# A change to a kernel

A Trainium2 kernel in raw Bass. Each change is traced through the code before it is run; then its result is given, and at the end why.

## The inputs

From the reference program:

~~~python
kernel_name = 'mk_perceiver_d1_seqx_r2_b5b8dc'
~~~

The reference program's inputs, by name, type and shape:

~~~text
x: float32 [2, 128, 2048]
ctx_4096: float32 [2, 2048, 2048]
L0_xattn_x1_scale: float32 [1]
L0_xattn_x1_zp: float32 [1]
L0_xattn_x2_scale: float32 [1]
L0_xattn_x2_zp: float32 [1]
L0_attn_Wq: float32 [2048, 2048]
L0_attn_Wkv: float32 [2048, 128]
L0_attn_Wo: float32 [2048, 2048]
L0_ffn_qweight: int32 [256, 2048]
L0_ffn_qzeros: int32 [16, 256]
L0_ffn_scales: float32 [16, 2048]
L0_ffn_bias: float32 [2048]
~~~

## The kernel

This version passes the check below. Parts that the changes do not touch are left out, as marked.

~~~python
import numpy as np
import concourse.bass as bass
from concourse import mybir
from contextlib import ExitStack
F32 = mybir.dt.float32
F32R = mybir.dt.float32r
BF16 = mybir.dt.bfloat16
U8 = mybir.dt.uint8
U16 = mybir.dt.uint16
I32 = mybir.dt.int32
ALU = mybir.AluOpType
ACT = mybir.ActivationFunctionType
AXX = mybir.AxisListType.X
P = 128
B = 2
D = 2048
KT = D // P
CH = 512
NCH = D // CH
HEADS = 32
DH = D // HEADS
GRP = 4
PAIRS = KT // GRP
UNITS = B * GRP
EPS = 1e-5
QSHIFT = 128.0
MASKED = -3.0e38
RAW = 2
SPLIT = 4
Q8 = 4
AHEAD = SPLIT
BITS = 4
GROUPSIZE = 128
QROWS = D * BITS // 32
HALVES = QROWS // P
PACK = 32 // BITS
PER_GROUP = GROUPSIZE // PACK
CTX_TILES = B * KT
GROUPS = D // GROUPSIZE
NPAIR = KT // 2
CBLK = 32
W_KV, W_Q, W_O, W_F, W_END = 0, 1, 1 + KT, 1 + 2 * KT, 1 + 3 * KT
POOL_UPPER = (W_O + 2, W_O + 3)
POOL_LOWER = (W_KV, W_O + 2, W_O + 3, W_F, W_F + 1, W_F + 2)
def slopes():
    start = 2.0 ** (-2.0 ** (-(np.log2(HEADS) - 3)))
    return [float(np.float32(start ** (i + 1))) for i in range(HEADS)]
def gemm_order(first, last):
    runs = [range(first)] + [[k] for k in range(first, KT - last)] + [range(KT - last, KT)]
    return [(k, b) for run in runs for b in range(B) for k in run]
def perceiver(nc, x, ctx_in, s1, z1, s2, z2, wq, wkv, wo, qweight, qzeros, scales, bias, out):
# ... lines 52 to 55 left out
    with ExitStack() as ec:
        def sb(name, shape, dt):
            return ec.enter_context(nc.sbuf_tensor(name, shape, dt))
        def sem(name):
            return ec.enter_context(nc.semaphore(name))
        resid = sb("resid", [P, B, D], F32)
        work = sb("work", [P, B, D], F32)
        xt_hi = sb("xt_hi", [P, KT, B * P], F32R)
        xt_lo = sb("xt_lo", [P, KT, B * P], F32R)
        raw = sb("raw", [P, RAW, D], F32)
        w_hi = sb("w_hi", [P, SPLIT, D], F32R)
        with nc.sbuf_tensor("ctx_raw", [P, Q8, D], F32) as ctx_raw:
            pass
        w_lo = sb("w_lo", [P, SPLIT, D], F32R)
        arena = sb("arena", [P, 3 * D], F32)
        alibi = sb("alibi", [P, GRP, 2, PAIRS, P], F32)
        with nc.sbuf_tensor("qt", [P, B, KT, P], F32) as qt:
            pass
        corr = sb("corr", [P, D], F32)
        corr_r = sb("corr_r", [P, D], F32R)
        kv_t = sb("kv_t", [P, B * P], F32)
        k_t = sb("k_t", [P, B * P], F32)
        v_rows = sb("v_rows", [P, B, DH], F32)
# ... lines 79 to 103 left out
        group_of = sb("group_of", [P, HALVES, P], F32R)
        rsum = sb("rsum", [P, B * P], F32R)
        part_lo = sb("part_lo", [P, 2], F32)
        one_row = sb("one_row", [P, 1], F32)
        q8 = arena[:, 0:D].bitcast(U8).rearrange("p (s n) -> p s n", s=4)
        q16 = arena[:, D:2 * D].bitcast(BF16).rearrange("p (s n) -> p s n", s=2)
        at = arena[:, 2 * D:3 * D].bitcast(BF16).rearrange("p (k m) -> p k m", k=KT)
        prob = arena[:, 0:D].rearrange("p (s n) -> p s n", s=2)
        prob_t = arena[:, D:2 * D].rearrange("p (s n) -> p s n", s=2)
        packed = arena[:, 0:2 * D].bitcast(I32).rearrange("p (h n) -> p h n", h=HALVES)
        scale_hi = arena[:, 2 * D:3 * D].bitcast(BF16).rearrange("p (h n) -> p h n", h=HALVES)
        a8 = qt[:, 0].rearrange("p k m -> p (k m)").bitcast(U8)
        a16 = qt[:, 1].rearrange("p k m -> p (k m)").bitcast(BF16).rearrange("p (b n) -> p b n", b=B)
        sel = qt[:, 0, KT // 2:KT // 2 + NCH, :]
        corr_z = qt[:, 1].rearrange("p k m -> p (k m)")
        zraw = kv_t[:].bitcast(I32)
        rsum_t = k_t[:].bitcast(F32R)
        rtmp = kv_t[:]
        scale = alibi[:].rearrange("p g a t k -> p (g a t k)").rearrange("p (h n) -> p h n", h=HALVES)
        alibi_flat = alibi[:].rearrange("p g a t k -> p g a (t k)")
        bank = ec.enter_context(nc.psum_tensor("bank", [P, 8, CH], F32))
        x_loaded = [sem(f"x_loaded{b}") for b in range(B)]
        prm_loaded = sem("prm_loaded")
        wkv_loaded = sem("wkv_loaded")
        ctx_loaded = [sem(f"ctx_loaded{s}") for s in range(Q8)]
        raw_loaded = [sem(f"raw_loaded{s}") for s in range(RAW)]
        packed_loaded = sem("packed_loaded")
        scales_loaded = sem("scales_loaded")
        corr_loaded = sem("corr_loaded")
        bias_loaded = sem("bias_loaded")
        k_dup = sem("k_dup")
        stored = sem("stored")
        idents_set = sem("idents_set")
        eps_set = sem("eps_set")
        pool_step = sem("pool_step")
        alibi_set = sem("alibi_set")
        dve_step = sem("dve_step")
        prm_set = sem("prm_set")
# ... lines 142 to 152 left out
        ctx_mm = sem("ctx_mm")
# ... lines 154 to 167 left out
        gemm_done = sem("gemm_done")
        kv_out = sem("kv_out")
        vt_done = sem("vt_done")
        v_out = sem("v_out")
        q_out = sem("q_out")
        qt_done = sem("qt_done")
        qt_out = sem("qt_out")
        score_done = sem("score_done")
        score_out = sem("score_out")
        mx_set = sem("mx_set")
        exp_done = sem("exp_done")
        prob_set = sem("prob_set")
        pt_done = sem("pt_done")
# ... lines 181 to 198 left out
        def raw_slot(w):
            return w % RAW
        def raw_arrivals(w):
            return 16 * ((w - W_Q) // RAW + 1)
        COLSUM_BANK = (4, 3)
        AT_BANK = 6
        def tr_bank(n, g):
            return g % 3 if n == 0 else 4 * (n % B) + g
        def nibble_slot(m):
            return work[:, 1, :] if m == 0 else raw[:, m % RAW, :]
        def nibble_values(m, e):
            return nibble_slot(m).bitcast(BF16).rearrange("p (n e) -> p n e", e=2)[:, :, e]
        def product_done(engine, stage, b):
            if b == 0:
                engine.wait_ge(gemm_done, stage + 1)
            else:
                engine.wait_ge(w_used, W_Q + KT * (stage + 1))
        def lower_part(engine, w):
            if w in POOL_LOWER:
                engine.wait_ge(pool_lo, POOL_LOWER.index(w) + 1)
            else:
                engine.wait_ge(split_lo, w + 1 - sum(v < w for v in POOL_LOWER))
        def upper_part(engine, w):
            engine.wait_ge(split_hi, w + 1 - sum(v < w for v in POOL_UPPER))
        @block.sync
        def _(sp):
            for i, p in enumerate((s1, z1, s2, z2)):
                sp.dma_start(prm[:, i:i + 1], p.unsqueeze(0).to_broadcast([P, 1])).then_inc(prm_loaded, 16)
            for s in range(Q8):
                sp.dma_start(ctx_raw[:, s, :], ctx_tiles[s]).then_inc(ctx_loaded[s], 16)
            sp.dma_start(resid[:, 1, :], x[1]).then_inc(x_loaded[1], 16)
            def ctx_groups(first, end):
                with sp.Fori(first, end) as g:
                    for s in range(Q8):
                        sp.wait_ge(ctx_q, g * Q8 + (s - Q8 + 1))
                        sp.dma_start(ctx_raw[:, s, :], ctx_tiles[g * Q8 + s]).then_inc(ctx_loaded[s], 16)
            ctx_groups(1, KT // Q8)
            sp.wait_ge(a8_set, 2)
            sp.dma_start(work[:, 1, :].rearrange("p (t n) -> p t n", t=KT), wkv_tile).then_inc(wkv_loaded, 16)
            ctx_groups(KT // Q8, CTX_TILES // Q8)
            for k in range(RAW):
                sp.dma_start(raw[:, raw_slot(W_Q + k), :], wq_tiles[k]).then_inc(raw_loaded[raw_slot(W_Q + k)], 16)
            def load_weight(tiles, base, k):
                lower_part(sp, base + k - RAW)
                s = raw_slot(base + k)
                sp.dma_start(raw[:, s, :], tiles[k]).then_inc(raw_loaded[s], 16)
            def weight_pairs(tiles, base, first, end):
                with sp.Fori(0, (end - first) // RAW) as g:
                    for i in range(RAW):
                        s = raw_slot(base + first + i)
                        sp.wait_ge(split_lo, g * RAW + (base + first + i - RAW))
                        sp.dma_start(raw[:, s, :], tiles[g * RAW + (first + i)]).then_inc(raw_loaded[s], 16)
            weight_pairs(wq_tiles, W_Q, 2, KT)
            sp.wait_ge(kv_out, 1)
            sp.dma_start(k_t[0:DH, :], kv_t[0:DH, :]).then_inc(k_dup, 16)
            sp.dma_start(k_t[DH:P, :], kv_t[0:DH, :]).then_inc(k_dup, 16)
            for k in range(6):
                load_weight(wo_tiles, W_O, k)
            sp.wait_ge(lo_out, 4 * 2 * B)
            sp.wait_ge(corr_zero, 1)
            for blk in range(3):
                r = slice(CBLK * blk, CBLK * blk + GROUPS)
                sp.dma_start(zraw[r, :], qzeros).then_inc(corr_loaded, 16)
                sp.dma_start(corr[r, :], scales).then_inc(corr_loaded, 16)
            for k in range(6, KT):
                load_weight(wo_tiles, W_O, k)
# ... lines 265 to 270 left out
                if k in (11, 13):
                    h = (k - 11) // 2
                    sp.dma_start(packed[:, h, :], qweight[h * P:(h + 1) * P, :]).then_inc(packed_loaded, 16)
            sp.wait_ge(corr_set, 1)
            for blk in range(2):
                sp.dma_start(corr[CBLK * blk + GROUPS:CBLK * blk + GROUPS + 1, :],
                             bias.unsqueeze(0)).then_inc(bias_loaded, 16)
            for b in range(B):
                for n in range(NCH):
                    sp.wait_ge(final_set, NCH * b + n + 1)
                    sp.dma_start(out[b, :, n * CH:(n + 1) * CH], work[:, b, n * CH:(n + 1) * CH]).then_inc(stored, 16)
            sp.wait_ge(stored, 16 * B * NCH)
        @block.gpsimd
        def _(pool):
            steps = [0]
            def link(ins):
                steps[0] += 1
                ins.then_inc(pool_step, 1)
                pool.wait_ge(pool_step, steps[0])
            link(nc.gpsimd.memset(ident[:], 0.0))
            nc.gpsimd.affine_select(out=ident[:], in_=ident[:], compare_op=ALU.not_equal, fill=1.0, base=0,
                                    pattern=[[-1, P]], channel_multiplier=1).then_inc(idents_set, 1)
            link(nc.gpsimd.memset(ident16[:], 0.0))
            nc.gpsimd.affine_select(out=ident16[:], in_=ident16[:], compare_op=ALU.not_equal, fill=1.0, base=0,
                                    pattern=[[-1, P]], channel_multiplier=1).then_inc(idents_set, 1)
            nc.gpsimd.memset(ones16[:], 1.0).then_inc(idents_set, 1)
            nc.gpsimd.memset(eps_col[:], EPS).then_inc(eps_set, 1)
            kq = kv_t[:, 0:P]
            link(nc.gpsimd.iota(kv_t[:, P:2 * P].bitcast(I32), pattern=[[1, P]], base=0, channel_multiplier=-1))
            link(nc.gpsimd.tensor_copy(kq, kv_t[:, P:2 * P].bitcast(I32)))
            sl = slopes()
            for h in range(HEADS):
                g, r = divmod(h, 2 * PAIRS)
                last = nc.gpsimd.tensor_scalar(alibi[:, g, r % 2, r // 2, :], kq, sl[h], None, ALU.mult)
            link(last)
            nc.gpsimd.affine_select(out=alibi[:].rearrange("p g a t k -> p (g a t) k"),
                                    in_=alibi[:].rearrange("p g a t k -> p (g a t) k"),
                                    compare_op=ALU.is_ge, fill=MASKED, base=0,
                                    pattern=[[0, HEADS], [-1, P]], channel_multiplier=1).then_inc(alibi_set, 1)
            wide = work[:, 1, 0:HALVES * P].rearrange("p (h c) -> p h c", h=HALVES)
            link(nc.gpsimd.memset(wide, 0.0))
            for h in range(HALVES):
                for blk in range(3):
# ... lines 314 to 318 left out
                    link(nc.gpsimd.affine_select(out=own, in_=own, compare_op=ALU.is_ge, fill=0.0,
                                                 base=PER_GROUP - 1, pattern=[[PER_GROUP, GROUPS // HALVES]],
                                                 channel_multiplier=-1))
            nc.gpsimd.tensor_copy(group_of[:], wide).then_inc(masks_set, 1)
            link(nc.gpsimd.memset(part_lo[:], 0.0))
            link(nc.gpsimd.memset(part_lo[CBLK:2 * CBLK, 0:1], -1.0))
            link(nc.gpsimd.memset(part_lo[2 * CBLK:3 * CBLK, 1:2], -1.0))
            link(nc.gpsimd.memset(one_row[:], 0.0))
            for blk in range(2):
                pool.wait_ge(masks_set, 1 + blk)
                nc.gpsimd.affine_select(out=one_row[:], in_=one_row[:], compare_op=ALU.not_equal, fill=1.0,
                                        base=-(CBLK * blk + GROUPS), pattern=[[0, 1]],
                                        channel_multiplier=1).then_inc(masks_set, 1)
            upper_part(pool, W_KV)
            pool.wait_ge(ctx_q, CTX_TILES)
            nc.gpsimd.tensor_tensor(w_lo[:, W_KV % SPLIT, :], work[:, 1, :],
                                    w_hi[:, W_KV % SPLIT, :].bitcast(F32), ALU.subtract).then_inc(pool_lo, 1)
            for w in POOL_UPPER:
                pool.wait_ge(raw_loaded[raw_slot(w)], raw_arrivals(w))
                pool.wait_ge(w_used, w - SPLIT + 1)
                nc.gpsimd.tensor_copy(w_hi[:, w % SPLIT, :], raw[:, raw_slot(w), :]).then_inc(pool_hi, 1)
                pool.wait_ge(pool_hi, POOL_UPPER.index(w) + 1)
                nc.gpsimd.tensor_tensor(w_lo[:, w % SPLIT, :], raw[:, raw_slot(w), :],
                                        w_hi[:, w % SPLIT, :].bitcast(F32), ALU.subtract).then_inc(pool_lo, 1)
            pool.wait_ge(lo_out, 4 * 2 * B)
            link(nc.gpsimd.memset(zraw.bitcast(F32), 0.0))
            nc.gpsimd.memset(corr[:], 0.0).then_inc(corr_zero, 1)
            pool.wait_ge(scale_set, HALVES)
            for w in POOL_LOWER[-3:]:
                m, e = divmod(w - W_F, 2)
                pool.wait_ge(d8_set, m + 1)
                pool.wait_ge(w_used, w - SPLIT + 1)
                nc.gpsimd.tensor_tensor(w_lo[:, w % SPLIT, :], nibble_values(m, e), scale[:, m // 4, :],
                                        ALU.mult).then_inc(pool_lo, 1)
        @block.scalar
        def _(act):
            def sqrt_of(n):
                b = n % B
                act.wait_ge(var_set, n + 1)
                nc.scalar.activation(sd[:, b:b + 1], var[:, b:b + 1], ACT.Sqrt).then_inc(sd_set, 1)
            def squares_of(n):
                b = n % B
                act.wait_ge(mean_set, n - 2)
                dump = bank[:, 4 * b:4 * b + 4, :].rearrange("p k n -> p (k n)")
                nc.scalar.activation(dump, resid[:, b, :], ACT.Square, bias=neg_mean[:, b:b + 1],
                                     accum_out=sq_sum[:, b:b + 1]).then_inc(sq_set, 1)
                act.wait_ge(sq_set, n - 2)
                nc.scalar.activation(sd[:, b:b + 1], sq_sum[:, b:b + 1], ACT.Sqrt, bias=eps_col[:],
                                     scale=1.0 / D).then_inc(sd_set, 1)
            def round_ctx(g, s):
                act.wait_ge(ctx_loaded[s], g * 16 + 16)
                nc.scalar.activation(q8[:, s], ctx_raw[:, s, :], ACT.Identity, bias=prm[:, 3:4],
                                     scale=inv[:, 2:3]).then_inc(ctx_q, 1)
            def quantise_rows(b):
                act.wait_ge(norm1, b + 1)
                nc.scalar.activation(a8[:, b * D:(b + 1) * D], work[:, b, :], ACT.Identity, bias=prm[:, 1:2],
                                     scale=inv[:, 0:1]).then_inc(a8_set, 1)
            def upper(n, g):
                b = n % B
                act.wait_ge(tr_done, 4 * (n if n < B else n - B) + g + 1)
                nc.scalar.activation(xt_hi[:, 4 * g:4 * g + 4, b * P:(b + 1) * P],
                                     bank[:, tr_bank(n, g), :].rearrange("p (t m) -> p t m", t=4),
                                     ACT.Copy).then_inc(hi_out, 1)
            def upper_w(w):
                if w == W_KV:
                    act.wait_ge(wkv_loaded, 16)
                else:
                    act.wait_ge(raw_loaded[raw_slot(w)], raw_arrivals(w))
                if w >= SPLIT:
                    act.wait_ge(w_used, w - SPLIT + 1)
                source = work[:, 1, :] if w == W_KV else raw[:, raw_slot(w), :]
                nc.scalar.activation(w_hi[:, w % SPLIT, :], source, ACT.Copy).then_inc(split_hi, 1)
# ... lines 391 to 394 left out
            def round_next(i):
                if i >= Q8:
                    act.wait_ge(ctx_c, i - Q8 + 1)
                round_ctx(i // Q8, i % Q8)
            for i in range(7):
# ... lines 400 to 403 left out
            with act.Fori(2, KT // Q8 + 1) as g:
                for s in range(Q8):
                    act.wait_ge(ctx_c, g * Q8 + (s - Q8 + 1))
                    round_ctx(g, s)
            sqrt_of(2)
# ... lines 409 to 413 left out
            with act.Fori(KT // Q8 + 2, CTX_TILES // Q8) as g:
                for s in range(Q8):
                    act.wait_ge(ctx_c, g * Q8 + (s - Q8 + 1))
                    round_ctx(g, s)
            act.wait_ge(eps_set, 1)
            upper_w(1)
            upper_w(2)
            squares_of(3)
            upper_w(3)
            for g in range(4):
                upper(1, g)
            for w in range(SPLIT, W_O):
                upper_w(w)
            def q_rows(b):
                product_done(act, 0, b)
                for n in range(NCH):
                    nc.scalar.activation(work[:, b, n * CH:(n + 1) * CH], bank[:, 4 * b + n, :],
                                         ACT.Copy).then_inc(q_out, 1)
            q_rows(0)
            upper_w(W_O)
            upper_w(W_O + 1)
            q_rows(1)
            def exps(u):
                act.wait_ge(mx_set, u + 1)
                for h in range(2 * PAIRS):
                    c = slice(h * P, (h + 1) * P)
                    ins = nc.scalar.activation(prob[:, u % 2, c], prob[:, u % 2, c], ACT.Exp,
                                               bias=neg_mx[:, u % 2, h:h + 1], accum_out=den[:, u % 2, h:h + 1])
                    if h % PAIRS == PAIRS - 1:
                        ins.then_inc(exp_done, 1)
            def probs_t_out(u):
                act.wait_ge(pt_done, 2 * u + 1)
                if u >= 2:
                    act.wait_ge(av_done, u - 1)
                nc.scalar.activation(prob_t[:, u % 2, 0:CH], bank[:, 4, :], ACT.Copy).then_inc(pt_out_act, 1)
            def heads_hi(u):
                b, g = divmod(u, GRP)
                act.wait_ge(av_done, u + 1)
                nc.scalar.activation(xt_hi[:, 4 * g:4 * g + 4, b * P:(b + 1) * P],
                                     bank[:, 6 + u % 2, :].rearrange("p (t m) -> p t m", t=4),
                                     ACT.Copy).then_inc(hi_out, 1)
            for u in range(UNITS):
                exps(u)
                if u >= 1:
                    probs_t_out(u - 1)
                if u >= 2:
                    heads_hi(u - 2)
            probs_t_out(UNITS - 1)
            heads_hi(UNITS - 2)
# ... lines 463 to 466 left out
            def less_eight(m):
                act.wait_ge(nib_set, m + 1)
                nc.scalar.activation(nibble_slot(m).bitcast(BF16), nibble_slot(m).bitcast(U16), ACT.Copy,
                                     bias=-8.0).then_inc(d8_set, 1)
            less_eight(0)
            upper_w(W_F - 1)
            act.wait_ge(bias_loaded, 16 * 2)
            nc.scalar.activation(corr_r[:], corr[:], ACT.Copy).then_inc(corr_hi, 1)
            less_eight(1)
            squares_of(4)
# ... lines 477 to 480 left out
            for g in range(4):
                upper(2 * B + 1, g)
            act.wait_ge(rs_done, 1)
            nc.scalar.activation(rsum_t, bank[:, 7, 0:B * P], ACT.Identity, bias=one_row[:]).then_inc(rs_set, 1)
            for m in range(3, NPAIR):
                less_eight(m)
        @block.vector
        def _(dve):
            steps = [0]
            def link(ins):
                steps[0] += 1
                ins.then_inc(dve_step, 1)
                dve.wait_ge(dve_step, steps[0])
            def moments(b):
                for c in range(NCH):
                    ins = nc.vector.bn_stats(stats[:, c, :], resid[:, b, c * CH:(c + 1) * CH])
                link(ins)
                link(nc.vector.bn_aggr(mv[:, b, :], stats[:].rearrange("p c s -> p (c s)")))
                nc.vector.tensor_scalar(var[:, b:b + 1], mv[:, b, 1:2], EPS, None, ALU.add).then_inc(var_set, 1)
            def mean_of(n):
                b = n % B
                link(nc.vector.reduce_sum(mv[:, b, 0:1], sums[:, b, :], AXX))
                link(nc.vector.tensor_scalar(mv[:, b, 0:1], mv[:, b, 0:1], 1.0 / D, None, ALU.mult))
                nc.vector.tensor_scalar(neg_mean[:, b:b + 1], mv[:, b, 0:1], -1.0, None,
                                        ALU.mult).then_inc(mean_set, 1)
            def variance_of(n):
                b = n % B
                dve.wait_ge(sq_set, n - 2)
                link(nc.vector.tensor_scalar(var[:, b:b + 1], sq_sum[:, b:b + 1], 1.0 / D, EPS, ALU.mult, ALU.add))
            def reciprocal_sd(n):
                b = n % B
                v, s0 = var[:, b:b + 1], sd[:, b:b + 1]
                dve.wait_ge(sd_set, n + 1)
                link(nc.vector.reciprocal(nt[:, 0:1], s0))
                link(nc.vector.tensor_tensor(nt[:, 1:2], v, nt[:, 0:1], ALU.mult))
                link(nc.vector.tensor_tensor(nt[:, 2:3], nt[:, 1:2], s0, ALU.add))
                link(nc.vector.tensor_scalar(nt[:, 3:4], nt[:, 2:3], 0.5, None, ALU.mult))
                link(nc.vector.reciprocal(rstd[:, b:b + 1], nt[:, 3:4]))
            def normalise(b):
                return nc.vector.tensor_scalar(work[:, b, :], resid[:, b, :], mv[:, b, 0:1], rstd[:, b:b + 1],
                                               ALU.subtract, ALU.mult)
            def remainder(n, g):
                b = n % B
                dve.wait_ge(hi_out, 4 * n + g + 1)
                nc.vector.tensor_tensor(xt_lo[:, 4 * g:4 * g + 4, b * P:(b + 1) * P],
                                        bank[:, tr_bank(n, g), :].rearrange("p (t m) -> p t m", t=4),
                                        xt_hi[:, 4 * g:4 * g + 4, b * P:(b + 1) * P].bitcast(F32),
                                        ALU.subtract).then_inc(lo_out, 1)
            def remainder_w(w):
                upper_part(dve, w)
                nc.vector.tensor_tensor(w_lo[:, w % SPLIT, :], raw[:, raw_slot(w), :],
                                        w_hi[:, w % SPLIT, :].bitcast(F32), ALU.subtract).then_inc(split_lo, 1)
# ... lines 533 to 544 left out
            def normalise_first(b):
                reciprocal_sd(b)
                if b == 1:
                    dve.wait_ge(masks_set, 1)
                normalise(b).then_inc(norm1, 1)
            def shift_first(b):
                dve.wait_ge(a8_set, b + 1)
                nc.vector.tensor_scalar(a16[:, b, :], a8[:, b * D:(b + 1) * D], -QSHIFT, None, ALU.add, ALU.add,
                                        accum_out=rowsum[:, b:b + 1]).then_inc(a16_set, 1)
                dve.wait_ge(a16_set, b + 1)
            def add_row_term(b):
                link(nc.vector.tensor_scalar(rowterm[:, b:b + 1], rowsum[:, b:b + 1], dif[:, 3:4], kdd[:],
                                             ALU.mult, ALU.add))
                link(nc.vector.tensor_scalar(rowterm[:, b:b + 1], rowterm[:, b:b + 1], ss[:], None, ALU.mult))
                link(nc.vector.tensor_scalar(resid[:, b, :], resid[:, b, :], rowterm[:, b:b + 1], None, ALU.add))
            def first_t_out(b):
                dve.wait_ge(at_done, b + 1)
                for h in range(2):
                    nc.vector.tensor_copy(at[:, 8 * h:8 * h + 8, b * P:(b + 1) * P],
                                          bank[:, AT_BANK + h, :].bitcast(BF16).rearrange("p (t m) -> p t m", t=8)
                                          ).then_inc(at_set, 1)
            def convert_ctx(s):
                nc.vector.tensor_scalar(q16[:, s % 2], q8[:, s], -QSHIFT, None, ALU.add).then_inc(ctx_c, 1)
            def colsums(b):
                dve.wait_ge(ctx_mm, KT * (b + 1))
                if b == 1:
                    dve.wait_ge(tr_done, 4)
                nc.vector.tensor_copy(work[:, 0, 0:CH], bank[:, COLSUM_BANK[b], :]).then_inc(colsum_out, 1)
            def first_residual(b):
                for n in range(NCH):
                    c = slice(n * CH, (n + 1) * CH)
                    dve.wait_ge(ctx_done, NCH * b + n + 1)
                    ins = nc.vector.scalar_tensor_tensor(out=resid[:, b, c], in0=bank[:, 4 * b + n, :], scalar=ss[:],
                                                         in1=resid[:, b, c], op0=ALU.mult, op1=ALU.add,
                                                         accum_out=sums[:, b, n:n + 1])
                ins.then_inc(epi1, 1)
                dve.wait_ge(epi1, b + 1)
# ... lines 582 to 587 left out
            def convert_next(i):
                dve.wait_ge(ctx_q, i + 1)
                if i >= 2:
                    dve.wait_ge(ctx_mm, i - 1)
                convert_ctx(i % Q8)
# ... lines 593 to 626 left out
            with dve.Fori(KT // Q8 + 2, CTX_TILES // Q8) as g:
                for s in range(Q8):
                    dve.wait_ge(ctx_q, g * Q8 + (s + 1))
                    dve.wait_ge(ctx_mm, g * Q8 + (s - 1))
                    convert_ctx(s)
            colsums(1)
# ... lines 633 to 644 left out
            dve.wait_ge(alibi_set, 1)
            nc.vector.tensor_copy(kv_t[:], bank[:, 7, 0:B * P]).then_inc(kv_out, 1)
            dve.wait_ge(vt_done, 1)
            nc.vector.tensor_copy(v_rows[:], bank[:, 7, B * P:B * P + B * DH].rearrange("p (b d) -> p b d", b=B)
                                  ).then_inc(v_out, 1)
            for w in range(SPLIT, W_O):
                remainder_w(w)
            def q_t_out(b):
                for g in range(4):
                    dve.wait_ge(qt_done, 4 * b + g + 1)
                    nc.vector.tensor_copy(qt[:, b, 4 * g:4 * g + 4, :],
                                          bank[:, 4 * b + g, :].rearrange("p (t m) -> p t m", t=4)).then_inc(qt_out, 1)
            def biased_scores(u):
                g = u % GRP
                dve.wait_ge(score_done, u + 1)
                if u >= 2:
                    dve.wait_ge(pt_done, 2 * (u - 1))
                for a in range(2):
                    ins = nc.vector.scalar_tensor_tensor(out=prob[:, u % 2, a * CH:(a + 1) * CH],
                                                         in0=bank[:, 2 * (u % 2) + a, :], scalar=DH ** -0.5,
                                                         in1=alibi_flat[:, g, a, :], op0=ALU.mult, op1=ALU.add)
                ins.then_inc(score_out, 1)
            def maxima(u):
                dve.wait_ge(score_out, u + 1)
                link(nc.vector.reduce_max(mx[:, u % 2, :], prob[:, u % 2].rearrange("p (h k) -> p h k", k=P), AXX))
                nc.vector.tensor_scalar(neg_mx[:, u % 2, :], mx[:, u % 2, :], -1.0, None, ALU.mult).then_inc(mx_set, 1)
            def over_sum(u):
                for a in range(2):
                    h = slice(a * PAIRS, (a + 1) * PAIRS)
                    dve.wait_ge(exp_done, 2 * u + a + 1)
                    link(nc.vector.reciprocal(rden[:, u % 2, h], den[:, u % 2, h]))
                    half = prob[:, u % 2, a * CH:(a + 1) * CH].rearrange("p (h k) -> p h k", k=P)
                    nc.vector.tensor_tensor(half, half, rden[:, u % 2, h].unsqueeze(2).to_broadcast([P, PAIRS, P]),
                                            ALU.mult).then_inc(prob_set, 1)
            def probs_t_out(u):
                dve.wait_ge(pt_done, 2 * u + 2)
                if u >= 2:
                    dve.wait_ge(av_done, u - 1)
                nc.vector.tensor_copy(prob_t[:, u % 2, CH:2 * CH], bank[:, 5, :]).then_inc(pt_out_dve, 1)
            def heads_lo(u):
                b, g = divmod(u, GRP)
                dve.wait_ge(hi_out, 4 * B + u + 1)
                nc.vector.tensor_tensor(xt_lo[:, 4 * g:4 * g + 4, b * P:(b + 1) * P],
                                        bank[:, 6 + u % 2, :].rearrange("p (t m) -> p t m", t=4),
                                        xt_hi[:, 4 * g:4 * g + 4, b * P:(b + 1) * P].bitcast(F32),
                                        ALU.subtract).then_inc(lo_out, 1)
            remainder_w(W_O)
            q_t_out(0)
            remainder_w(W_O + 1)
            biased_scores(0)
            maxima(0)
            q_t_out(1)
            for u in range(UNITS):
                if u + 1 < UNITS:
                    biased_scores(u + 1)
                if u >= 1:
                    probs_t_out(u - 1)
                if u + 1 < UNITS:
# ... lines 703 to 709 left out
            def nibbles(m):
                h, s = divmod(m, 4)
                dve.wait_ge(packed_loaded, 16 * (h + 1))
                if m >= 3:
                    lower_part(dve, W_F + 2 * (m - RAW))
                    lower_part(dve, W_F + 2 * (m - RAW) + 1)
                elif m >= 1:
                    lower_part(dve, W_F - 3 + m)
                nc.vector.tensor_scalar(nibble_slot(m).bitcast(I32), packed[:, h, :], BITS * s, 0x000F000F,
                                        ALU.logical_shift_right, ALU.bitwise_and).then_inc(nib_set, 1)
# ... lines 720 to 744 left out
            def ffn_upper(w):
                m, e = divmod(w - W_F, 2)
                dve.wait_ge(d8_set, m + 1)
                dve.wait_ge(w_used, w - SPLIT + 1)
                nc.vector.tensor_tensor(w_hi[:, w % SPLIT, :], nibble_values(m, e), scale_hi[:, m // 4, :],
                                        ALU.mult).then_inc(split_hi, 1)
            def ffn_lower(w):
                m, e = divmod(w - W_F, 2)
                nc.vector.tensor_tensor(w_lo[:, w % SPLIT, :], nibble_values(m, e), scale[:, m // 4, :],
                                        ALU.mult).then_inc(split_lo, 1)
            def second_residual(b):
                product_done(dve, 1, b)
                for n in range(NCH):
                    c = slice(n * CH, (n + 1) * CH)
                    ins = nc.vector.scalar_tensor_tensor(out=resid[:, b, c], in0=bank[:, 4 * b + n, :], scalar=1.0,
                                                         in1=resid[:, b, c], op0=ALU.mult, op1=ALU.add,
                                                         accum_out=sums[:, b, n:n + 1])
                ins.then_inc(resid2, 1)
                dve.wait_ge(resid2, b + 1)
# ... lines 764 to 805 left out
        def _(pe):
            mm = nc.tensor.matmul
            def first_transposes(b):
                pe.wait_ge(a16_set, b + 1)
                for k in range(KT):
                    ins = nc.tensor.transpose(bank[:, AT_BANK + k // 8, :].bitcast(BF16)[:, (k % 8) * P:(k % 8 + 1) * P],
                                              a16[:, b, k * P:(k + 1) * P], ident16[:])
                ins.then_inc(at_done, 1)
            def ctx_tile(b, k, slot, start, stop):
                for n in range(NCH):
                    mm(bank[:, 4 * b + n, :], at[:, k, b * P:(b + 1) * P], q16[:, slot, n * CH:(n + 1) * CH],
                       start=start, stop=False)
                if start and b == 1:
                    pe.wait_ge(epi1, 1)
                for n in range(NCH):
                    r = P // NCH * n
                    ins = mm(bank[r:r + P // NCH, COLSUM_BANK[b], :], ones16[:, 0:P // NCH],
                             q16[:, slot, n * CH:(n + 1) * CH], start=start, stop=stop)
                ins.then_inc(ctx_mm, 1)
            def ctx_pairs(b, first):
                with pe.Fori(first, KT - 1, 2) as k:
                    for s in range(2):
                        pe.wait_ge(ctx_c, k + (KT * b + 1 + s))
                        ctx_tile(b, k + s, (1 + s) % 2, False, False)
                pe.wait_ge(ctx_c, KT * (b + 1))
                ctx_tile(b, KT - 1, 1, False, True)
            def zero_point(b):
                pe.wait_ge(colsum_out, b + 1)
                for n in range(NCH):
                    mm(bank[:, 4 * b + n, :], sel[:, n, :], work[:, 0, 0:CH], start=False,
                       stop=True).then_inc(ctx_done, 1)
# ... lines 837 to 864 left out
            def keys_values():
                lower_part(pe, W_KV)
                pe.wait_ge(lo_out, 8)
                for k in range(KT):
                    c = slice(k * P, (k + 1) * P)
                    for left, right, first, last in ((w_hi, xt_hi, True, False), (w_hi, xt_lo, False, False),
                                                     (w_lo, xt_hi, False, True)):
                        ins = mm(bank[:, 7, 0:B * P], left[:, 0, c], right[:, k, :],
                                 start=first and k == 0, stop=last and k == KT - 1)
                ins.then_inc(w_used, 1)
            def q_transposes(b):
                pe.wait_ge(q_out, 4 * b + 4)
                for t in range(KT):
                    ins = nc.tensor.transpose(bank[:, 4 * b + t // 4, (t % 4) * P:(t % 4 + 1) * P],
                                              work[:, b, t * P:(t + 1) * P], ident[:])
                    if t % 4 == 3:
                        ins.then_inc(qt_done, 1)
            def value_rows():
                pe.wait_ge(kv_out, 1)
                for b in range(B):
                    ins = nc.tensor.transpose(bank[:, 7, B * P + b * DH:B * P + (b + 1) * DH],
                                              kv_t[DH:P, b * P:(b + 1) * P], ident[DH:P, DH:P])
                ins.then_inc(vt_done, 1)
# ... lines 888 to 915 left out
                lower_part(pe, W_Q + k)
                pe.wait_ge(lo_out, 4 * (b + 1))
                product(W_Q + k, k, b)
            def scores(u):
                b, g = divmod(u, GRP)
                if u == 0:
                    pe.wait_ge(qt_out, 4)
                    pe.wait_ge(k_dup, 32)
                if u == GRP:
                    pe.wait_ge(qt_out, 8)
                if u >= 2:
                    pe.wait_ge(score_out, u - 1)
                for t in range(PAIRS):
                    for a in range(2):
                        h = slice(a * DH, (a + 1) * DH)
                        ins = mm(bank[:, 2 * (u % 2) + a, t * P:(t + 1) * P], qt[h, b, PAIRS * g + t, :],
                                 k_t[h, b * P:(b + 1) * P], start=True, stop=True)
                ins.then_inc(score_done, 1)
            def probs_t(u):
                if u == 0:
                    pe.wait_ge(qt_out, 8)
                else:
                    pe.wait_ge(pt_out_act, u)
                    pe.wait_ge(pt_out_dve, u)
                for a in range(2):
                    pe.wait_ge(prob_set, 2 * u + a + 1)
                    for t in range(PAIRS):
                        h = a * PAIRS + t
                        ins = nc.tensor.transpose(bank[:, 4 + a, t * P:(t + 1) * P],
                                                  prob[:, u % 2, h * P:(h + 1) * P], ident[:])
                    ins.then_inc(pt_done, 1)
            def attend(u):
                b = u // GRP
                pe.wait_ge(pt_out_act, u + 1)
                pe.wait_ge(pt_out_dve, u + 1)
                if u >= 2:
                    pe.wait_ge(lo_out, 4 * B + u - 1)
                for a in range(2):
                    ins = mm(bank[a * DH:(a + 1) * DH, 6 + u % 2, :], v_rows[:, b, :],
                             prob_t[:, u % 2, a * CH:(a + 1) * CH], start=True, stop=True)
                ins.then_inc(av_done, 1)
            scores(0)
            scores(1)
            q_transposes(1)
            for u in range(UNITS):
                probs_t(u)
                if u + 2 < UNITS:
                    scores(u + 2)
                if u >= 1:
                    attend(u - 1)
            pe.wait_ge(score_out, UNITS)
            pe.wait_ge(lo_out, 4 * B + GRP)
            for k, b in gemm_order(AHEAD, AHEAD):
                if (k, b) == (1, 0):
                    attend(UNITS - 1)
# ... lines 971 to 976 left out
            def row_sums():
                pe.wait_ge(lo_out, 4 * 3 * B)
                for k in range(KT):
                    for part in (xt_hi, xt_lo):
                        ins = mm(bank[:, 7, 0:B * P], group_of[:, k // PACK, :], part[:, k, :],
                                 start=k == 0 and part is xt_hi, stop=k == KT - 1 and part is xt_lo)
                ins.then_inc(rs_done, 1)
# ... lines 984 to 1001 left out
_INS = ['x', 'ctx_4096', 'L0_xattn_x1_scale', 'L0_xattn_x1_zp', 'L0_xattn_x2_scale', 'L0_xattn_x2_zp',
        'L0_attn_Wq', 'L0_attn_Wkv', 'L0_attn_Wo', 'L0_ffn_qweight', 'L0_ffn_qzeros', 'L0_ffn_scales', 'L0_ffn_bias']
def kernel(**inputs):
# ... lines 1005 to 1010 left out
    for name in _INS:
        a = _np.ascontiguousarray(inputs[name])
        arrays[f"in_{name}"] = a
        args.append(nc.dram_tensor(f"in_{name}", a.shape, _mybir.dt.from_np(a.dtype), kind="ExternalInput").ap())
    args.append(nc.dram_tensor("out_x", (B, P, D), _mybir.dt.float32, kind="ExternalOutput").ap())
# ... lines 1016 to 1019 left out
~~~

## The check

Each version is built for the chip and then run in the instruction-level simulator with its race detector on. The run must end, and the outputs must be finite and agree with the reference within bounds. A version can fail by a data race, a semaphore race, a deadlock, NaN or inf, wrong values, a read of memory that it has not written, or a refusal by the build. The simulator fills memory that was never written with NaN and refuses most reads of bytes that still belong to an earlier tile.

## Change 1, to the kernel above

~~~diff
--- before.py
+++ after.py
@@ -59,6 +59,8 @@
         def sem(name):
             return ec.enter_context(nc.semaphore(name))
         resid = sb("resid", [P, B, D], F32)
+        with nc.sbuf_tensor("qt_lo", [P, B, KT, P], F32R) as qt_lo:
+            pass
         work = sb("work", [P, B, D], F32)
         xt_hi = sb("xt_hi", [P, KT, B * P], F32R)
         xt_lo = sb("xt_lo", [P, KT, B * P], F32R)
@@ -67,9 +69,14 @@
         with nc.sbuf_tensor("ctx_raw", [P, Q8, D], F32) as ctx_raw:
             pass
         w_lo = sb("w_lo", [P, SPLIT, D], F32R)
-        arena = sb("arena", [P, 3 * D], F32)
-        alibi = sb("alibi", [P, GRP, 2, PAIRS, P], F32)
-        with nc.sbuf_tensor("qt", [P, B, KT, P], F32) as qt:
+        arena = sb("arena", [P, 2 * D], F32)
+        with nc.sbuf_tensor("k_split", [P, 2, B, 2, P], F32R) as k_split:
+            pass
+        arena_end = sb("arena_end", [P, D], F32)
+        alibi = sb("alibi", [P, GRP, 2 * PAIRS, P], F32)
+        with nc.sbuf_tensor("early", [P, B, D], F32) as early:
+            pass
+        with nc.sbuf_tensor("qt_hi", [P, B, KT, P], F32R) as qt_hi:
             pass
         corr = sb("corr", [P, D], F32)
         corr_r = sb("corr_r", [P, D], F32R)
@@ -107,20 +114,20 @@
         one_row = sb("one_row", [P, 1], F32)
         q8 = arena[:, 0:D].bitcast(U8).rearrange("p (s n) -> p s n", s=4)
         q16 = arena[:, D:2 * D].bitcast(BF16).rearrange("p (s n) -> p s n", s=2)
-        at = arena[:, 2 * D:3 * D].bitcast(BF16).rearrange("p (k m) -> p k m", k=KT)
+        at = arena_end[:].bitcast(BF16).rearrange("p (k m) -> p k m", k=KT)
         prob = arena[:, 0:D].rearrange("p (s n) -> p s n", s=2)
         prob_t = arena[:, D:2 * D].rearrange("p (s n) -> p s n", s=2)
         packed = arena[:, 0:2 * D].bitcast(I32).rearrange("p (h n) -> p h n", h=HALVES)
-        scale_hi = arena[:, 2 * D:3 * D].bitcast(BF16).rearrange("p (h n) -> p h n", h=HALVES)
-        a8 = qt[:, 0].rearrange("p k m -> p (k m)").bitcast(U8)
-        a16 = qt[:, 1].rearrange("p k m -> p (k m)").bitcast(BF16).rearrange("p (b n) -> p b n", b=B)
-        sel = qt[:, 0, KT // 2:KT // 2 + NCH, :]
-        corr_z = qt[:, 1].rearrange("p k m -> p (k m)")
+        scale_hi = arena_end[:].bitcast(BF16).rearrange("p (h n) -> p h n", h=HALVES)
+        a8 = early[:, 0].bitcast(U8)
+        a16 = early[:, 1].bitcast(BF16).rearrange("p (b n) -> p b n", b=B)
+        sel = early[:, 0, D // 2:D // 2 + NCH * P].rearrange("p (n m) -> p n m", n=NCH)
+        corr_z = early[:, 1]
         zraw = kv_t[:].bitcast(I32)
         rsum_t = k_t[:].bitcast(F32R)
         rtmp = kv_t[:]
-        scale = alibi[:].rearrange("p g a t k -> p (g a t k)").rearrange("p (h n) -> p h n", h=HALVES)
-        alibi_flat = alibi[:].rearrange("p g a t k -> p g a (t k)")
+        scale = alibi[:].rearrange("p g h k -> p (g h k)").rearrange("p (h n) -> p h n", h=HALVES)
+        alibi_flat = alibi[:].rearrange("p g h k -> p g (h k)")
         bank = ec.enter_context(nc.psum_tensor("bank", [P, 8, CH], F32))
         x_loaded = [sem(f"x_loaded{b}") for b in range(B)]
         prm_loaded = sem("prm_loaded")
@@ -132,6 +139,9 @@
         corr_loaded = sem("corr_loaded")
         bias_loaded = sem("bias_loaded")
         k_dup = sem("k_dup")
+        k_zero = sem("k_zero")
+        k_hi_set = sem("k_hi_set")
+        k_lo_set = sem("k_lo_set")
         stored = sem("stored")
         idents_set = sem("idents_set")
         eps_set = sem("eps_set")
@@ -171,7 +181,8 @@
         v_out = sem("v_out")
         q_out = sem("q_out")
         qt_done = sem("qt_done")
-        qt_out = sem("qt_out")
+        qt_hi_out = sem("qt_hi_out")
+        qt_lo_out = sem("qt_lo_out")
         score_done = sem("score_done")
         score_out = sem("score_out")
         mx_set = sem("mx_set")
@@ -249,9 +260,6 @@
                         sp.wait_ge(split_lo, g * RAW + (base + first + i - RAW))
                         sp.dma_start(raw[:, s, :], tiles[g * RAW + (first + i)]).then_inc(raw_loaded[s], 16)
             weight_pairs(wq_tiles, W_Q, 2, KT)
-            sp.wait_ge(kv_out, 1)
-            sp.dma_start(k_t[0:DH, :], kv_t[0:DH, :]).then_inc(k_dup, 16)
-            sp.dma_start(k_t[DH:P, :], kv_t[0:DH, :]).then_inc(k_dup, 16)
             for k in range(6):
                 load_weight(wo_tiles, W_O, k)
             sp.wait_ge(lo_out, 4 * 2 * B)
@@ -301,10 +309,10 @@
             sl = slopes()
             for h in range(HEADS):
                 g, r = divmod(h, 2 * PAIRS)
-                last = nc.gpsimd.tensor_scalar(alibi[:, g, r % 2, r // 2, :], kq, sl[h], None, ALU.mult)
+                last = nc.gpsimd.tensor_scalar(alibi[:, g, r, :], kq, sl[h], None, ALU.mult)
             link(last)
-            nc.gpsimd.affine_select(out=alibi[:].rearrange("p g a t k -> p (g a t) k"),
-                                    in_=alibi[:].rearrange("p g a t k -> p (g a t) k"),
+            nc.gpsimd.affine_select(out=alibi[:].rearrange("p g h k -> p (g h) k"),
+                                    in_=alibi[:].rearrange("p g h k -> p (g h) k"),
                                     compare_op=ALU.is_ge, fill=MASKED, base=0,
                                     pattern=[[0, HEADS], [-1, P]], channel_multiplier=1).then_inc(alibi_set, 1)
             wide = work[:, 1, 0:HALVES * P].rearrange("p (h c) -> p h c", h=HALVES)
@@ -333,6 +341,8 @@
             pool.wait_ge(ctx_q, CTX_TILES)
             nc.gpsimd.tensor_tensor(w_lo[:, W_KV % SPLIT, :], work[:, 1, :],
                                     w_hi[:, W_KV % SPLIT, :].bitcast(F32), ALU.subtract).then_inc(pool_lo, 1)
+            pool.wait_ge(ctx_mm, CTX_TILES)
+            nc.gpsimd.memset(k_split[:].bitcast(F32), 0.0).then_inc(k_zero, 1)
             for w in POOL_UPPER:
                 pool.wait_ge(raw_loaded[raw_slot(w)], raw_arrivals(w))
                 pool.wait_ge(w_used, w - SPLIT + 1)
@@ -424,13 +434,31 @@
                 upper(1, g)
             for w in range(SPLIT, W_O):
                 upper_w(w)
+                if w == SPLIT + 1:
+                    act.wait_ge(kv_out, 1)
+                    for a in range(2):
+                        act.dma_start(k_t[a * DH:(a + 1) * DH, :], kv_t[0:DH, :]).then_inc(k_dup, 16)
+                if w == SPLIT + 4:
+                    act.wait_ge(k_dup, 2 * 16)
+                    act.wait_ge(k_zero, 1)
+                    for a in range(2):
+                        nc.scalar.activation(k_split[a * DH:(a + 1) * DH, 0, :, a, :],
+                                             k_t[a * DH:(a + 1) * DH, :].rearrange("p (b k) -> p b k", b=B),
+                                             ACT.Copy).then_inc(k_hi_set, 1)
             def q_rows(b):
                 product_done(act, 0, b)
                 for n in range(NCH):
                     nc.scalar.activation(work[:, b, n * CH:(n + 1) * CH], bank[:, 4 * b + n, :],
                                          ACT.Copy).then_inc(q_out, 1)
+            def q_t_hi(b):
+                for g in range(4):
+                    act.wait_ge(qt_done, 4 * b + g + 1)
+                    nc.scalar.activation(qt_hi[:, b, 4 * g:4 * g + 4, :],
+                                         bank[:, 4 * b + g, :].rearrange("p (t m) -> p t m", t=4),
+                                         ACT.Copy).then_inc(qt_hi_out, 1)
             q_rows(0)
             upper_w(W_O)
+            q_t_hi(0)
             upper_w(W_O + 1)
             q_rows(1)
             def exps(u):
@@ -453,6 +481,8 @@
                                      bank[:, 6 + u % 2, :].rearrange("p (t m) -> p t m", t=4),
                                      ACT.Copy).then_inc(hi_out, 1)
             for u in range(UNITS):
+                if u == 1:
+                    q_t_hi(1)
                 exps(u)
                 if u >= 1:
                     probs_t_out(u - 1)
@@ -649,11 +679,22 @@
                                   ).then_inc(v_out, 1)
             for w in range(SPLIT, W_O):
                 remainder_w(w)
-            def q_t_out(b):
+                if w == SPLIT + 4:
+                    dve.wait_ge(k_hi_set, 2)
+                    for a in range(2):
+                        half = slice(a * DH, (a + 1) * DH)
+                        nc.vector.tensor_tensor(k_split[half, 1, :, a, :],
+                                                k_t[half, :].rearrange("p (b k) -> p b k", b=B),
+                                                k_split[half, 0, :, a, :].bitcast(F32),
+                                                ALU.subtract).then_inc(k_lo_set, 1)
+            def q_t_lo(b):
+                dve.wait_ge(qt_done, 4 * b + 4)
                 for g in range(4):
-                    dve.wait_ge(qt_done, 4 * b + g + 1)
-                    nc.vector.tensor_copy(qt[:, b, 4 * g:4 * g + 4, :],
-                                          bank[:, 4 * b + g, :].rearrange("p (t m) -> p t m", t=4)).then_inc(qt_out, 1)
+                    dve.wait_ge(qt_hi_out, 4 * b + g + 1)
+                    nc.vector.tensor_tensor(qt_lo[:, b, 4 * g:4 * g + 4, :],
+                                            bank[:, 4 * b + g, :].rearrange("p (t m) -> p t m", t=4),
+                                            qt_hi[:, b, 4 * g:4 * g + 4, :].bitcast(F32),
+                                            ALU.subtract).then_inc(qt_lo_out, 1)
             def biased_scores(u):
                 g = u % GRP
                 dve.wait_ge(score_done, u + 1)
@@ -662,7 +703,7 @@
                 for a in range(2):
                     ins = nc.vector.scalar_tensor_tensor(out=prob[:, u % 2, a * CH:(a + 1) * CH],
                                                          in0=bank[:, 2 * (u % 2) + a, :], scalar=DH ** -0.5,
-                                                         in1=alibi_flat[:, g, a, :], op0=ALU.mult, op1=ALU.add)
+                                                         in1=alibi_flat[:, g, a * CH:(a + 1) * CH], op0=ALU.mult, op1=ALU.add)
                 ins.then_inc(score_out, 1)
             def maxima(u):
                 dve.wait_ge(score_out, u + 1)
@@ -689,11 +730,11 @@
                                         xt_hi[:, 4 * g:4 * g + 4, b * P:(b + 1) * P].bitcast(F32),
                                         ALU.subtract).then_inc(lo_out, 1)
             remainder_w(W_O)
-            q_t_out(0)
+            q_t_lo(0)
             remainder_w(W_O + 1)
             biased_scores(0)
             maxima(0)
-            q_t_out(1)
+            q_t_lo(1)
             for u in range(UNITS):
                 if u + 1 < UNITS:
                     biased_scores(u + 1)
@@ -919,21 +960,22 @@
             def scores(u):
                 b, g = divmod(u, GRP)
                 if u == 0:
-                    pe.wait_ge(qt_out, 4)
-                    pe.wait_ge(k_dup, 32)
+                    pe.wait_ge(qt_lo_out, 4)
+                    pe.wait_ge(k_lo_set, 2)
                 if u == GRP:
-                    pe.wait_ge(qt_out, 8)
+                    pe.wait_ge(qt_lo_out, 8)
                 if u >= 2:
                     pe.wait_ge(score_out, u - 1)
                 for t in range(PAIRS):
-                    for a in range(2):
-                        h = slice(a * DH, (a + 1) * DH)
-                        ins = mm(bank[:, 2 * (u % 2) + a, t * P:(t + 1) * P], qt[h, b, PAIRS * g + t, :],
-                                 k_t[h, b * P:(b + 1) * P], start=True, stop=True)
+                    for q_part, part, first, last in ((qt_hi, 0, True, False), (qt_hi, 1, False, False),
+                                                      (qt_lo, 0, False, True)):
+                        ins = mm(bank[:, 2 * (u % 2) + t // 2, (t % 2) * 2 * P:(t % 2 + 1) * 2 * P],
+                                 q_part[:, b, PAIRS * g + t, :], k_split[:, part, b].rearrange("p a k -> p (a k)"),
+                                 start=first, stop=last)
                 ins.then_inc(score_done, 1)
             def probs_t(u):
                 if u == 0:
-                    pe.wait_ge(qt_out, 8)
+                    pe.wait_ge(qt_lo_out, 8)
                 else:
                     pe.wait_ge(pt_out_act, u)
                     pe.wait_ge(pt_out_dve, u)
@@ -952,15 +994,16 @@
                     pe.wait_ge(lo_out, 4 * B + u - 1)
                 for a in range(2):
                     ins = mm(bank[a * DH:(a + 1) * DH, 6 + u % 2, :], v_rows[:, b, :],
-                             prob_t[:, u % 2, a * CH:(a + 1) * CH], start=True, stop=True)
+                             prob_t[:, u % 2, :].rearrange("p (t a q) -> p a t q", t=PAIRS, a=2)[:, a],
+                             start=True, stop=True)
                 ins.then_inc(av_done, 1)
             scores(0)
             scores(1)
             q_transposes(1)
             for u in range(UNITS):
-                probs_t(u)
                 if u + 2 < UNITS:
                     scores(u + 2)
+                probs_t(u)
                 if u >= 1:
                     attend(u - 1)
             pe.wait_ge(score_out, UNITS)
~~~

### Trace

1. The diff in order.
- `qt_lo` takes and releases space just before `work`; both are 2·16·128·4 = 2·2048·4 = 16 KiB, so `qt_lo[:, b]` is `work[:, b]`.
- `arena` splits into `arena` and `arena_end`; `k_split` (2·2·2·128·4 = 4 KiB) lies under the first half of `arena_end`, so under `at` and `scale_hi`.
- `early` and `qt_hi` (16 KiB each) replace `qt` under `corr` and `corr_r`; views are renamed.
- Semaphores `k_zero`, `k_hi_set`, `k_lo_set`, `qt_hi_out`, `qt_lo_out` appear; `qt_out` goes.
- SP loses the `k_dup` copies; ACT issues them.
- `alibi` takes natural head order.
- Pool zeroes `k_split`; ACT and DVE fill it; `q_t_hi`/`q_t_lo` split Q.
- `scores` becomes three F32R matmuls per pair; `attend` takes a strided `prob_t`; `scores(u + 2)` moves before `probs_t(u)`.

2. Space. Released tensors lie inside tensors that follow at the same address; the largest is 16 KiB under 16 KiB. Live allocation is unchanged: 16 + 8 KiB of arena equals 24 KiB. The views keep their bytes: `sel` starts at float 1024 of `early[:, 0]`, which is old `KT // 2` times 128.

3. Can `k_split` be zeroed while `at` is still read? Pool has `pool.wait_ge(ctx_mm, CTX_TILES)`, 32. Each `ctx_tile` increments once, on its last colsum matmul, after the four that read `at`; 2·16 tiles give 32. The Trainium skill's TensorE page says matmuls complete in program order, so 32 means every read of `at` is over. `zero_point` reads `sel` and `work`, not `at`.

4. The K copies. ACT at w = 5 waits `kv_out` 1 and issues two DMAs; at w = 8 it waits `k_dup` 32, the full total of both, so no partial count passes. It then waits `k_zero` 1 and writes `[64, 2, 128]` blocks at part 0. DVE waits `k_hi_set` 2 and subtracts into part 1; its two SBUF inputs start at the same partition, 0 or 64. PE waits `k_lo_set` 2, which carries ACT's and Pool's writes through DVE's and ACT's waits. The zero blocks a ≠ half stay zero in both parts, so every byte read is written. Later `rsum_t` and `zraw` overwrite `k_t` and `kv_t` far after; the `zraw` memset waits `lo_out` 16.

5. Does that add a cycle? `kv_out` is incremented by DVE before `remainder_w(4)`. ACT's `upper_w(5)` waits `w_used` 2, so keys and values are already out. At w = 8 ACT needs the DMAs and Pool's memset; Pool's place needs only `ctx_q`, the upper part of W_KV and `ctx_mm`, all older. DVE at w = 8 waits on ACT work that follows `upper_w(8)`, which needs `w_used` 5; that needs lower parts through w = 4, already issued by Pool (W_KV) and DVE (w = 1 to 4). SP's removed wait guarded only the moved copies, and ACT now makes that wait. No cycle.

6. `qt_lo` over `work`. Can DVE overwrite rows that PE is transposing? `q_t_lo(b)` starts with `dve.wait_ge(qt_done, 4 * b + 4)`, so all 16 transposes of `work[:, b]` are complete. `q_rows(1)` writes the other half from `q_t_lo(0)`. The next writer of `work[:, 1]` printed is `nibbles(0)`, which waits `packed_loaded`; `packed` overlays `prob`, and its DMA is issued at k = 11 of the Wo loads, after SP's wait for `lo_out` 16, which every unit's heads precede. The later normalise of `work` is in left-out lines but depends on the Wo product, which PE starts after `score_out` 8.

7. `qt_hi` over `early`. ACT writes it after `qt_done`, long after `sel` and `a16` were read for the context product. `corr` is zeroed after `lo_out` 16, hence after every score. `scale_hi` over `k_split` is written on left-out lines; its source `scale` lies over `alibi`, which the last `biased_scores` reads after the last scores.

8. PSUM sharing in the Q split. ACT reads bank 4b+g after `qt_done` 4b+g+1; DVE reads it after `qt_hi_out` 4b+g+1, so the two readers never meet on a bank. `scores(0)` writes banks 0 and 1, `scores(1)` 2 and 3, after `qt_lo_out` 4. `probs_t(0)` writes 4 and 5 after `qt_lo_out` 8; `attend(0)` follows for 6.

9. Order on the engines. ACT: `q_rows(0)`, `upper_w(17)`, `q_t_hi(0)`, `upper_w(18)`, `q_rows(1)`, `exps(0)`, `q_t_hi(1)`. DVE: `q_t_lo(0)`, `biased_scores(0)`, `maxima(0)`, `q_t_lo(1)`. `exps(0)` needs `mx_set` 1, which precedes `q_t_lo(1)`; `q_t_hi(1)` needs `q_transposes(1)`, which PE issues after `scores(1)`. PE then runs `scores(2)`, needing `score_out` 1, already given, and `probs_t(0)`. The call of `q_transposes(0)` is left out; it needs `q_out` 4, given before ACT blocks on `qt_done`.

10. Does the swap close a loop? `scores(u + 2)` waits `score_out` u+1, so `biased_scores(u)`, which waits `pt_done` 2(u−1), given by `probs_t(u-2)`, earlier on PE. For u = 5, `scores(7)` needs `score_out` 6, so `biased_scores(5)`, needing `pt_done` 8 from `probs_t(3)`. It advances.

11. Values. For t = 3 the output is bank 2(u%2)+1, columns 256–511, order (t, a), so head 2t+a = 6, 7. `alibi[:, g, r, :]` uses the same r. Groups t = 0 and 1 share a bank, yet each runs start to stop before the next starts; the PSUM page says the start clears bits, not data. hi·hi + hi·lo + lo·hi drops only lo·lo. `probs_t` keeps natural order; `"p (t a q) -> p a t q"` at a picks heads 2t+a, giving columns t·128+q as formerly. `attend` waits on both copy semaphores, so reading across both halves is covered, and rewriting waits `av_done`.

12. Legality. The moving operand in `attend` is `[128, 4, 128]` with 512 columns against a flat 512-column output: one bank, a free pattern of two steps. Whether the builder wants equal ranks is not stated. The Pool memset is on SBUF with a 4-byte dtype. The K and Q parts consumed as F32R are written through F32R outputs, except the exact zeros.

13. The riskiest access is `qt_lo` written over `work`, closed by `dve.wait_ge(qt_done, 4 * b + 4)`; next is `k_split` over `at`, closed by `ctx_mm` 32. What remains is a possible refusal of the 3-D moving operand or the F32 memset of F32R bytes. The forecast is a pass.

Verdict before the run: it passes the check (chance of passing: 82 in 100).

### Result

The version passed the check.

## Why change 1 passed

A near version deadlocked:

~~~text
DeadlockException: Deadlock detected!
simulate(): machine quiescent with 16 timeline(s) still parked — deadlock:
  core 0 I-1098: parked on SemWait { wait: SyncWait { sync_type: semaphore, id: 116, ant_name: Some("k_hi_set"), wait_mode: sem_ge_imm, wait_value: Some(2), wait_reg: None }, receive_overhead_ns: 7 }
  core 0 I-2127: parked on SemWait { wait: SyncWait { sync_type: semaphore, id: 147, ant_name: Some("split_lo"), wait_mode: sem_ge_imm, wait_value: Some(9), wait_reg: None }, receive_overhead_ns: 12 }
[cut]
~~~

From that version to this one:

~~~diff
--- before.py
+++ after.py
@@ -261,7 +261,4 @@
                         sp.dma_start(raw[:, s, :], tiles[g * RAW + (first + i)]).then_inc(raw_loaded[s], 16)
             weight_pairs(wq_tiles, W_Q, 2, KT)
-            sp.wait_ge(kv_out, 1)
-            sp.dma_start(k_t[0:DH, :], kv_t[0:DH, :]).then_inc(k_dup, 16)
-            sp.dma_start(k_t[DH:P, :], kv_t[0:DH, :]).then_inc(k_dup, 16)
             for k in range(6):
                 load_weight(wo_tiles, W_O, k)
@@ -438,4 +435,8 @@
             for w in range(SPLIT, W_O):
                 upper_w(w)
+                if w == SPLIT + 1:
+                    act.wait_ge(kv_out, 1)
+                    for a in range(2):
+                        act.dma_start(k_t[a * DH:(a + 1) * DH, :], kv_t[0:DH, :]).then_inc(k_dup, 16)
                 if w == SPLIT + 4:
                     act.wait_ge(k_dup, 2 * 16)
~~~

The risk was a loop through the K copies. DVE, after `remainder_w(8)`, runs `dve.wait_ge(k_hi_set, 2)`. ACT feeds `k_hi_set` only after `act.wait_ge(k_dup, 2 * 16)`, so the copies must be issued by work that does not need `remainder_w(9)`.

In the near version SP issued them after `weight_pairs(wq_tiles, W_Q, 2, KT)`. That loop waits for `split_lo` at g·2 + 1 + i. At g = 4, i = 0 it wants 9. Pool does W_KV's lower part, so `remainder_w(w)` brings `split_lo` to w, and DVE stood at 8. DVE waited for ACT, ACT for SP's copies, SP for DVE.

The message shows a `k_hi_set` wait for 2 and a `split_lo` wait for 9. It names no engine; the latter is an immediate 9 with no register, so it is likely `lower_part(pe, W_Q + k)` at k = 8, parked behind the same loop, since SP's wait value is computed from its `Fori` index.

Here ACT issues `act.dma_start(k_t[a * DH:(a + 1) * DH, :], ...)` at w = 5, after `act.wait_ge(kv_out, 1)`. DVE gives `kv_out` before its loop from `remainder_w(4)`, so that wait needs nothing later. In the kernel before the change, SP's position was safe: `k_dup` was awaited only by `scores(0)`, not inside DVE's loop.

The rule comes from the code: waits on one queue block what follows them.

On a chip. No chip run of this version is shown, and a pass in the simulator leaves that open.

The trace in hindsight. Step 5 decided it: it followed `kv_out`, ACT's wait and DVE's wait and found no cycle, though it never asked why SP's old place would now close one.

Step 2 is false in "the largest is 16 KiB under 16 KiB": `ctx_raw` is 4·2048·4 bytes, 32 KiB, under `w_lo` of 32 KiB.

Step 5's "`w_used` 2, so keys and values are already out" is short of a reason rather than false: `q_rows(1)` reads banks 4 to 7, so the product for b = 1 overwrites bank 7, where the keys and values stood, and must follow DVE's copies out of it. The product's own lines are left out; the explicit `kv_out` wait does not rest on them.

Steps 6, 7 and 9 touch left-out lines and say so for the normalise, `scale_hi` and `q_transposes(0)`. The pass settles step 13's two builder doubts, for the checker.

To carry over. When a change adds a mid-loop wait on a DMA's result, check which queue issues that DMA and whether an earlier wait on that queue needs a later trip of the loop that now waits.
